# A change to a kernel

A Trainium2 kernel in raw Bass. Each change is traced through the code before it is run; then its result is given, and at the end why.

## The inputs

The reference program's inputs, by name, type and shape:

~~~text
x: float32 [8, 256, 256]
ctx_1024: float32 [8, 120, 256]
L0_attn_Wq: float32 [256, 1024]
L0_attn_Wk: float32 [256, 1024]
L0_attn_Wv: float32 [256, 1024]
L0_attn_Wo: float32 [1024, 256]
L0_attn_bo: float32 [256]
L0_xattn_Wq: float32 [256, 256]
L0_xattn_Wk: float32 [256, 256]
L0_xattn_Wv: float32 [256, 256]
L0_xattn_gru_wih: float32 [768, 256]
L0_xattn_gru_whh: float32 [768, 256]
L0_xattn_gru_bih: float32 [768]
L0_xattn_gru_bhh: float32 [768]
L0_xattn_slot_norm_w: float32 [256]
L0_xattn_input_norm_w: float32 [256]
L0_ffn_gate_w: float32 [256, 8]
L0_ffn_gate_b: float32 [8]
L0_ffn_sh_w1: float32 [256, 1024]
L0_ffn_sh_b1: float32 [1024]
L0_ffn_sh_w2: float32 [1024, 256]
L0_ffn_sh_b2: float32 [256]
L0_ffn_ew1: float32 [8, 256, 1024]
L0_ffn_eb1: float32 [8, 1024]
L0_ffn_ew2: float32 [8, 1024, 256]
L0_ffn_eb2: float32 [8, 256]
~~~

## The kernel

This version passes the check below. Parts that the changes do not touch are left out, as marked.

~~~python
import itertools
from contextlib import ExitStack
import concourse.bass as bass
from concourse import mybir
F32 = mybir.dt.float32
F16 = mybir.dt.float16
BF16 = mybir.dt.bfloat16
U32 = mybir.dt.uint32
I32 = mybir.dt.int32
ALU = mybir.AluOpType
ACT = mybir.ActivationFunctionType
AX = mybir.AxisListType.X
P = 128
WS = 64.0
# ... lines 15 to 26 left out
def decoder_layer(nc, a, out):
    PE, SC, VE, PO, SY = nc.tensor, nc.scalar, nc.vector, nc.gpsimd, nc.sync
    NB, S, D = a["x"].shape
    M = a["ctx_1024"].shape[1]
    INNER = a["L0_attn_Wq"].shape[1]
    HD = 64
    E, _, I = a["L0_ffn_ew1"].shape
    T = NB * S
    NT, DC, IC = T // P, D // P, I // P
    PAIRS = INNER // P
    ITEMS = NB * PAIRS
    DOUBLES = PAIRS // 2
    STAGES = NB * DOUBLES
    G3 = 3 * D
    GT = 512
    NG = T // GT
# ... lines 43 to 50 left out
    with top:
        def sb(ctx, name, shape, dt=F32):
            return ctx.enter_context(nc.sbuf_tensor(name, shape, dt))
        def sem(name):
            return top.enter_context(nc.semaphore(name))
        STAGED = 3
        ps = top.enter_context(nc.psum_tensor("ps", [P, 8, 512], F32))
# ... lines 58 to 128 left out
        def context_loads():
# ... lines 130 to 141 left out
            for n, (dst, src) in enumerate(loads):
                SY.dma_start(dst, src, allow_slow_non_contiguous=n >= 6).then_inc(xw_in, 16)
# ... lines 144 to 150 left out
        wst = [sb(held, f"wst{i}", [P, DC * INNER]) for i in range(4)]
        wqkv = [sb(held, f"wqkv{i}", [P, DC, 3, INNER], F16) for i in range(2)]
        wihT = part(wst[0], 0, DC * G3).rearrange("p (c n) -> p c n", c=DC)
        sqc = part(wst[1], 0, D)
        wb = part(wst[2], 0, DC * G3).rearrange("p (c n) -> p c n", c=DC)
        wa = part(wst[2], 4 * DC * G3, DC * D).rearrange("p (c n) -> p c n", c=DC)
        pnT = part(wst[3], 0, DC * NB * M).rearrange("p (c n) -> p c n", c=DC)
        wbh = [part(wst[0], 2 * DC * G3 * i, DC * G3, F16).rearrange("p (c n) -> p c n", c=DC) for i in range(2)]
        pnh = [part(wst[1], 2 * DC * NB * M * i, DC * NB * M, F16).rearrange("p (c n) -> p c n", c=DC) for i in range(2)]
        vw = [w[:, :, :, :].rearrange("p c k n -> p (c k n)").rearrange("p (b n) -> p b n", b=NB) for w in wqkv]
# ... lines 161 to 167 left out
        def prep_tensor(n):
# ... lines 169 to 171 left out
            elif n <= KEYS:
# ... lines 173 to 180 left out
            elif n < CONTEXTS:
# ... lines 182 to 187 left out
            elif n < FOLDS:
# ... lines 189 to 195 left out
            elif n < KEYS:
# ... lines 197 to 213 left out
        def prep_vector(n):
            bank = ps[:, 6, :]
            VE.wait_ge(xw_mm, n + 1)
            if n < TURNS:
# ... lines 218 to 220 left out
                src = bank if s < 2 else bank.rearrange("p (c n) -> p c n", c=DC)
                if k == 0:
                    if s == 0:
                        VE.wait_ge(w_lo, 13)
                    VE.tensor_copy(cols(wihT), src).then_inc(xw_out, 1)
                else:
                    VE.tensor_scalar(cols(whh[0]), src, WS, None, ALU.mult).then_inc(xw_hi, 1)
                    VE.wait_ge(xw_hi, s + 1)
                    VE.scalar_tensor_tensor(cols(whh[1]), src, WS, cols(whh[0]), ALU.mult,
                                            ALU.subtract).then_inc(xw_out, 1)
            elif n < CONTEXTS:
# ... lines 232 to 234 left out
            elif n < FOLDS:
# ... lines 236 to 248 left out
        def context_biases():
# ... lines 250 to 254 left out
            VE.tensor_scalar(snw[:, :], nw[:, 1, :], XSCALE * WS, None, ALU.mult).then_inc(bias_done, 1)
            VE.wait_ge(bias_done, 4)
        def context_squares(b):
            if b == 0:
                SC.wait_ge(xw_in, 16 * NLOAD)
                SC.wait_ge(w_lo, 13)
# ... lines 261 to 272 left out
        FOLDED = [(wb, wbh, r, slice(0, G3), WS) for r in range(DC)] + [
            (pnT, pnh, r, slice(k * half, (k + 1) * half), 1.0) for k in range(2) for r in range(DC)]
        FOLDED_AT = {26: (0,), 27: (1,), 28: (2,), 29: (3, 4), 30: (5,)}
        def folded_high(q):
            src, parts, r, cols, scale = FOLDED[q]
            if q == 0:
                PO.wait_ge(xw_out, FOLDS)
            PO.tensor_scalar(parts[0][:, r, cols], src[:, r, cols], scale, None, ALU.mult).then_inc(c_made, 1)
        def folded_low(q):
            src, parts, r, cols, scale = FOLDED[q]
            VE.wait_ge(c_made, 1 + q + 1)
            VE.scalar_tensor_tensor(parts[1][:, r, cols], src[:, r, cols], scale, parts[0][:, r, cols], ALU.mult,
# ... lines 285 to 287 left out
        def vw_tensor(i):
            b, k = i // 2, i % 2
            before = [q for q in range(i) if vw_bank(q) == vw_bank(i)]
            if before:
                PE.wait_ge(vw_lo, before[-1] + 1)
            elif i == 0:
                PE.wait_ge(h_out, SHARES_MADE - KEYS)
                PE.wait_ge(xw_out, KEYS + len(FOLDED))
            elif i == 1:
                PE.wait_ge(qk_out, ITEMS)
            elif i < 4:
                PE.wait_ge(pT_out, 2 * STAGES)
            else:
                PE.wait_ge(o_hi, STAGES)
                PE.wait_ge(o_lo, STAGES)
# ... lines 303 to 314 left out
        sh = [[part(wst[2 + g], 2 * DC * GT * i, DC * GT, F16).rearrange("p (c n) -> p c n", c=DC) for i in range(2)]
              for g in range(2)]
        sq = part(wst[2], 4 * DC * GT, DC * GT).rearrange("p (c n) -> p c n", c=DC)
        sqs = part(wst[3], 4 * DC * GT, GT)
# ... lines 319 to 392 left out
        w_in, x_in = loaded[0:4], loaded[4:7]
        with ExitStack() as c:
            wo = [sb(c, f"wo{i}", [P, PAIRS, D], F16) for i in range(2)]
# ... lines 396 to 398 left out
            v_sb = [sb(c, f"v{i}", [P, S // P, 2, P]) for i in range(2)]
            prob = [sb(c, f"prob{i}", [P, 4, 384]) for i in range(2)]
            pT = sb(c, "pT", [P, 4, 384])
            oT = [sb(c, f"oT{i}", [P, PAIRS, S], F16) for i in range(2)]
            nmx, den, rden = ([sb(c, f"{k}{u}", [P, 4, 2]) for u in range(2)] for k in ("nmx", "den", "rden"))
            bst = sb(c, "bst", [P, 2, 6])
            mv = sb(c, "mv", [P, 2, 2])
            ve = sb(c, "ve", [P, 2])
            rstd = sb(c, "rstd", [P, 2])
            warm = sb(c, "warm", [P, 1])
            piece = [sb(c, f"piece{u}", [P, I]) for u in range(STAGED)]
            parted = [sb(c, f"parted{u}", [P, 2 * I], F16) for u in range(STAGED)]
# ... lines 411 to 417 stand in the diff
            qk_out, v_out, masked, exped = (sem(k) for k in ("qk_out", "v_out", "masked", "exped"))
            recip, normed, pT_out, o_hi, o_lo = (
                sem(k) for k in ("recip", "normed", "pT_out", "o_hi", "o_lo"))
            y_added, y_stat, y_rstd, y_out = (sem(k) for k in ("y_added", "y_stat", "y_rstd", "y_out"))
            nc.all_engine_barrier()
            FIRST, LAST = -2, STAGES
            WARM = 16
# ... lines 425 to 434 stand in the diff
                return t[:, :, COLS[h]]
            def query_tile(t):
                return slice(0, P) if t == 0 else slice(P, 3 * P)
            def batch_ending(j):
                return j // DOUBLES - 1 if j >= DOUBLES and j % DOUBLES == 0 else None
            def batch_turned(j):
                return j // DOUBLES + X_EARLY if j % DOUBLES == 1 and j // DOUBLES + X_EARLY < NB else None
            def input_bank(b):
                return 7 if b == 0 else 6
            SHARES_FROM = 8
            def share_at(j):
                n = j - SHARES_FROM
# ... lines 447 to 452 left out
            low_shares, high_at, made = {}, {}, 0
            for j in range(LOW_FROM, STAGES):
                for place, n in enumerate(room(j)):
                    n = min(n, LOW_SHARES * PIECES - made)
                    low_shares[j, place] = range(made, made + n)
                    for q in range(PIECES):
                        if made <= LOW_SHARES * q < made + n:
                            high_at.setdefault(j - 1, []).append(q)
# ... lines 461 to 468 left out
            def piece_place(q):
                src = piece_source(q)
                return piece[q % STAGED][:, :].rearrange("p (k n) -> p k n", k=src.shape[1])
# ... lines 472 to 477 left out
            def piece_high(q):
                SC.wait_ge(p_in[q % STAGED], 16 * (q // STAGED + 1))
                if q >= STAGED:
                    SC.wait_ge(p_out[q % STAGED], 16 * (q // STAGED))
                SC.mul(piece_part(q, 0), like_part(q), WS).then_inc(p_hi, 1)
            def piece_low(n):
# ... lines 484 to 490 left out
                VE.scalar_tensor_tensor(share(piece_part(q, 1)), share(like_part(q)), WS, share(piece_part(q, 0)), ALU.mult,
# ... lines 492 to 499 left out
            def attention_sync():
                xv = a["x"].rearrange("b (t p) d -> p (b t) d", p=P)
                wv = {k: a[f"L0_attn_W{k}"].rearrange("(c p) n -> p c n", p=P) for k in "qkv"}
                into = [w[:, :].rearrange("p (c n) -> p c n", c=DC) for w in wst]
                SY.dma_start(xs[:, 0:2, :], xv[:, 0:2, :]).then_inc(x_in[0], 16)
                SY.dma_start(into[WK][:, :, COLS[0]], wv["k"][:, :, COLS[0]]).then_inc(w_in[WK], 16)
                SY.dma_start(xs[:, 2:4, :], xv[:, 2:4, :]).then_inc(x_in[1], 16)
                for h, landed in ((1, w_more), (2, w_rest)):
                    for n, k in ((WQ, "q"), (WK, "k"), (WV, "v")):
                        SY.dma_start(into[n][:, :, COLS[h]], wv[k][:, :, COLS[h]]).then_inc(landed, 16)
                SY.dma_start(wst[WO][:, :].rearrange("p (s n) -> p s n", s=PAIRS),
                             a["L0_attn_Wo"].rearrange("(s p) n -> p s n", p=P)).then_inc(w_in[WO], 16)
# ... lines 512 to 518 left out
                SY.dma_start(rows_x[0:P, :], zrow[:, :]).then_inc(zeroed, 16)
                SY.dma_start(back_y[0:P, :], zrow[:, 0:D]).then_inc(zeroed, 16)
                for q in range(PIECES + STAGED - 1):
                    if PIECES_EARLY <= q < PIECES:
                        piece_load(q)
                    if q >= STAGED - 1:
                        piece_store(q - STAGED + 1)
                for q in range(PIECES - STAGED, PIECES):
                    SY.wait_ge(p_out[q % STAGED], 16 * (q // STAGED + 1))
            def attention_loads():
                wv = {k: a[f"L0_attn_W{k}"].rearrange("(c p) n -> p c n", p=P) for k in "qkv"}
                into = [w[:, :].rearrange("p (c n) -> p c n", c=DC) for w in wst]
                SC.dma_start(into[WQ][:, :, COLS[0]], wv["q"][:, :, COLS[0]]).then_inc(w_in[WQ], 16)
# ... lines 532 to 537 stand in the diff
                    PO.wait_ge(recip, 2 * m + p + 1)
                    for h in (2 * p, 2 * p + 1):
                        for t in range(2):
                            r = query_tile(t)
                            PO.tensor_scalar(prob[u][:, h, r], prob[u][:, h, r], rden[u][:, h, t:t + 1],
                                             1.0, ALU.mult, ALU.mult).then_inc(normed, 1)
                def add_bias(b):
                    PO.wait_ge(x_turned, b + 1)
                    PO.wait_ge(bo_in, 16)
                    rows = xs[:, 2 * b:2 * b + 2, :]
                    PO.tensor_tensor(rows, rows, bo[:, :].unsqueeze(1).broadcast_to((P, 2, D)),
                                     ALU.add).then_inc(bo_added, 1)
# ... lines 550 to 555 stand in the diff
                    if 0 <= j + 1 < STAGES:
                        normalise(j + 1, 0)
                        normalise(j + 1, 1)
                    if batch_ending(j) is not None and j < LAST:
                        root(batch_ending(j))
                    if j == 8:
                        context_root()
                    for q in FOLDED_AT.get(j, ()):
                        folded_high(q)
                square_sums(0)
                root(NB - 1)
                slot_root(0)
                PO.wait_ge(zeroed, 32)
            def attention_tensor():
# ... lines 570 to 580 left out
                def turn_prob(m):
                    for p in range(2):
                        if m + 1 < STAGES:
                            PE.wait_ge(masked, 8 * (m + 1) + 4 * (p + 1))
# ... lines 585 to 590 left out
                def project_qk(n):
                    b, cols = n // PAIRS, slice(n % PAIRS * P, n % PAIRS * P + P)
                    if n >= 1:
                        PE.wait_ge(qk_out, n)
                    if n % PAIRS == 0:
                        PE.wait_ge(x_hi, b + 1)
                        PE.wait_ge(x_lo, b + 1)
                    for k in range(2):
                        if n == 0:
                            PE.wait_ge(w_lo, k + 1)
                        if n == 2:
                            PE.wait_ge(w_lo, k + 4)
                        if n == PAIRS // 2:
                            PE.wait_ge(w_lo, k + 7)
                        w = [[wqkv[h][:, ch, k, cols] for h in range(2)] for ch in range(DC)]
                        x = [[batch_xT(h, b)[:, ch, :] for h in range(2)] for ch in range(DC)]
                        mm = split_matmuls(PE, ps[:, 0, k * S:(k + 1) * S], list(zip(w, x)))
                    mm.then_inc(qk_mm, 1)
# ... lines 609 to 614 stand in the diff
                            for h in range(2):
                                r = slice(HD * h, HD * h + HD)
                                mm = PE.matmul(ps[:, 2 + 2 * p + h, query_tile(t)], qk[p][r, 0, t * P:t * P + P],
                                               qk[p][r, 1, 0:(t + 1) * P], start=True, stop=True)
                        mm.then_inc(s_mm, 1)
                def weigh_values(m):
                    PE.wait_ge(pT_out, 2 * (m + 1))
                    PE.wait_ge(v_out, min(m + 2, STAGES))
                    for p in range(2):
                        for t, key, at in ((0, 0, 0), (1, 0, P), (1, 1, 2 * P)):
                            for h in range(2):
                                r = slice(HD * h, HD * h + HD)
                                mm = PE.matmul(ps[r, 1, (2 * p + t) * P:(2 * p + t) * P + P], v_sb[m % 2][:, key, p, r],
# ... lines 628 to 630 left out
                def project_v(m):
                    b, at = m // DOUBLES, m % DOUBLES * 2 * P
                    if m == 0:
                        PE.wait_ge(w_lo, 3)
# ... lines 635 to 637 left out
                    elif m == 1:
                        PE.wait_ge(v_out, 1)
                    if m == 1:
                        PE.wait_ge(w_lo, 6)
                    if m == DOUBLES // 2:
                        PE.wait_ge(w_lo, 9)
                    for t in range(S // P):
                        x = [[batch_xT(h, b)[:, ch, t * P:t * P + P] for h in range(2)] for ch in range(DC)]
                        w = [[wqkv[h][:, ch, 2, at:at + 2 * P] for h in range(2)] for ch in range(DC)]
                        mm = split_matmuls(PE, ps[:, 1, t * 2 * P:(t + 1) * 2 * P], list(zip(x, w)))
                    mm.then_inc(v_mm, 1)
                def output_projection(m):
# ... lines 650 to 652 left out
                    if b == 0:
                        PE.wait_ge(w_lo, 10 + slot // 2)
# ... lines 655 to 657 left out
                    elif b >= 1 and slot == 0:
                        PE.wait_ge(y_added, b)
                    for t in range(2):
                        o = [[oT[h][:, s, t * P:t * P + P] for h in range(2)] for s in (slot, slot + 1)]
                        w = [[wo[h][:, s, :] for h in range(2)] for s in (slot, slot + 1)]
                        mm = split_matmuls(PE, ps[:, 7, t * D:t * D + D], list(zip(o, w)), first=slot == 0 and t == 0,
                                           last=slot == PAIRS - 2, skip_group_check=True)
# ... lines 665 to 671 left out
                for j in range(FIRST, LAST + 1):
                    if 0 <= j + 1 < STAGES:
                        scores(j + 1)
                    if 0 <= j - 1 < STAGES:
# ... lines 676 to 678 left out
                        if j == STAGES - 1:
                            prep_tensor(share_at(j))
                        weigh_values(j - 1)
                    if j + 2 < STAGES:
                        project_qk(2 * (j + 2))
                    if share_at(j) is not None and j < STAGES - 1:
# ... lines 685 to 691 left out
                    if 0 <= j < STAGES:
                        turn_prob(j)
                    if 0 <= j - 1 < STAGES:
                        output_projection(j - 1)
                    if j + 2 < STAGES:
                        project_qk(2 * (j + 2) + 1)
                    if j == FIRST:
                        turn_inputs(1)
                    if batch_turned(j) is not None:
                        PE.wait_ge(x_hi, batch_turned(j))
                        PE.wait_ge(x_lo, batch_turned(j))
                        turn_inputs(batch_turned(j))
                    if 0 <= j + 1 < STAGES:
                        project_v(j + 1)
                squares(0)
                vw_tensor(4)
                vw_tensor(5)
                vw_tensor(6)
            def attention_scalar():
                def inputs_high(b):
                    SC.wait_ge(x_turned, b + 1)
# ... lines 713 to 730 stand in the diff
                            SC.activation(at, at, ACT.Exp, bias=nmx[u][:, h, t:t + 1], scale=-1.0,
                                          accum_out=den[u][:, h, t:t + 1]).then_inc(exped, 1)
                def queries_keys(n):
                    SC.wait_ge(qk_mm, n + 1)
                    if n >= 2:
                        SC.wait_ge(s_mm, n - 1)
                    SC.mul(qk[n % 2][:, :, :], ps[:, 0, :].rearrange("p (k t) -> p k t", k=2), 1 / WS).then_inc(qk_out, 1)
                def probs_turned(m):
                    SC.wait_ge(p_turned, 2 * m + 2)
                    if m >= 1:
                        SC.wait_ge(o_mm, m)
                    SC.copy(pT[:, 2:4, :], ps[:, 4:6, 0:384]).then_inc(pT_out, 1)
                def values_out(m):
                    SC.wait_ge(v_mm, m + 1)
                    if m >= 2:
                        SC.wait_ge(o_mm, m - 1)
                    SC.mul(v_sb[m % 2][:, :, :, :], ps[:, 1, :].rearrange("p (t m n) -> p t m n", t=2, m=2),
                           1 / WS).then_inc(v_out, 1)
                def heads_high(m):
                    slot, b = 2 * (m % DOUBLES), m // DOUBLES
                    SC.wait_ge(o_mm, m + 1)
                    if b >= 1:
# ... lines 753 to 775 stand in the diff
                        probs_turned(j)
                    if SHARES <= j < 2 * SHARES:
                        context_squares(2 * (j - SHARES))
# ... lines 779 to 795 stand in the diff
                high_part(1)
                vw_high(2)
                vw_high(3)
                squared_slots(1)
                vw_high(4)
            def attention_vector():
                def inputs_low(b):
                    VE.wait_ge(x_hi, b + 1)
                    bank = input_bank(b)
                    VE.tensor_tensor(batch_xT(1, b),
                                     ps[:, bank, :].rearrange("p (c t) -> p c t", c=DC),
# ... lines 807 to 813 stand in the diff
                                            ALU.mult, ALU.subtract).then_inc(w_lo, 1)
                def masks(m, p):
                    u = m % 2
                    VE.wait_ge(s_mm, 2 * m + p + 1)
                    if p == 0 and m >= 2:
                        VE.wait_ge(p_turned, 2 * (m - 1))
                    for h in (2 * p, 2 * p + 1):
                        for t in range(2):
                            r = query_tile(t)
                            VE.tensor_tensor_reduce(prob[u][:, h, r], ps[:, 2 + h, r], mask[:, r], -SCALE, HIGHEST,
                                                    ALU.add, ALU.min, nmx[u][:, h, t:t + 1]).then_inc(masked, 1)
                def reciprocals(m, p):
# ... lines 826 to 833 left out
                def heads_low(m):
                    slot = 2 * (m % DOUBLES)
                    hi, lo = (oT[i][:, slot:slot + 2, :].rearrange("p s q -> p (s q)") for i in range(2))
                    VE.wait_ge(o_hi, m + 1)
                    VE.tensor_tensor(lo, ps[:, 1, :], hi, ALU.subtract).then_inc(o_lo, 1)
                def add_projection(b):
                    rows = xs[:, 2 * b:2 * b + 2, :]
                    VE.wait_ge(bo_added, b + 1)
                    VE.wait_ge(y_mm, SHARES * (b + 1))
                    VE.scalar_tensor_tensor(rows, ps[:, 7, :].rearrange("p (t n) -> p t n", n=D), 1 / WS, rows, ALU.mult,
# ... lines 844 to 862 left out
                weight_low(0)
                weight_low(1)
                weight_low(2)
                VE.wait_ge(const_cut, 3)
                for j in range(FIRST, LAST + 1):
                    if 0 <= j + 1 < STAGES:
                        masks(j + 1, 0)
                        masks(j + 1, 1)
                    if j == LAST:
                        vw_low(0)
                        vw_low(1)
                    for n in low_shares.get((j, 0), ()):
# ... lines 875 to 880 stand in the diff
                        probs_turned(j)
                    if 0 <= j + 1 < STAGES:
                        reciprocals(j + 1, 1)
                    if batch_ending(j - 1) is not None and j - 1 < LAST:
                        first_norm(batch_ending(j - 1))
                    share = share_at(j)
                    if share is not None and share < KEYS:
                        prep_vector(share)
                    for q in FOLDED_AT.get(j - 1, ()):
                        folded_low(q)
                    for i in LOW_AT.get(j, ()):
                        weight_low(i)
                    for n in low_shares.get((j, 1), ()):
                        piece_low(n)
                    for n in low_shares.get((j, 2), ()):
# ... lines 896 to 903 left out
                    if j == FIRST:
                        inputs_low(1)
                    if batch_turned(j) is not None:
                        inputs_low(batch_turned(j))
                    if batch_ending(j) is not None and j < LAST:
# ... lines 909 to 932 left out
        tri, earlier, lg = (mask[:, k * P:(k + 1) * P] for k in range(3))
# ... lines 934 to 937 left out
        def norm_back(g):
            PE.wait_ge(s_out, 2 * (STEPS - NG + g + 1))
            if g >= 2:
                PE.wait_ge(gate_out, g - 1)
            for t in range(TG):
                for ch in range(DC):
                    at = (t % 2) * D + ch * P
                    tr = PE.transpose(ps[:, norm_pair(g) + t // 2, at:at + P], slots[:, g, ch, t * P:t * P + P],
                                      ident[:, :])
            tr.then_inc(n_back, 1)
# ... lines 948 to 974 left out
        def norm_forth(g):
            PE.wait_ge(n_norm, TG * (g + 1))
            for ch in range(DC):
                for t in range(TG):
                    tr = PE.transpose(ps[:, norm_pair(g) + ch, t * P:t * P + P], xs[:, g * TG + t, ch * P:ch * P + P],
                                      ident[:, :])
            tr.then_inc(n_forth, 1)
# ... lines 982 to 988 left out
        def gate_cuts():
            VE.wait_ge(gate_in, 32)
            VE.tensor_scalar(gwh[0][:, :, :], gw[:, :, :], WS, None, ALU.mult).then_inc(gate_cut, 1)
            VE.wait_ge(gate_cut, 1)
            VE.scalar_tensor_tensor(gwh[1][:, :, :], gw[:, :, :], WS, gwh[0][:, :, :], ALU.mult,
                                    ALU.subtract).then_inc(gate_cut, 1)
        def norm_gate(g):
            PE.wait_ge(gate_cut, 2)
            PE.wait_ge(n_lo, g + 1)
            PE.wait_ge(n_hi, g + 1)
            for t in range(TG):
                x = [[xT[:, g, i, ch, t * P:t * P + P] for i in range(2)] for ch in range(DC)]
                w = [[gwh[i][:, ch, :] for i in range(2)] for ch in range(DC)]
                mm = split_matmuls(PE, ps[:, norm_pair(g), t * E:t * E + E], list(zip(x, w)))
            mm.then_inc(gate_mm, 1)
        def norm_logits(g):
            VE.wait_ge(gate_mm, g + 1)
            VE.scalar_tensor_tensor(lg[:, g * TG:(g + 1) * TG, :],
                                    ps[:, norm_pair(g), 0:TG * E].rearrange("p (t e) -> p t e", e=E), 1 / WS,
# ... lines 1008 to 1033 left out
        with ExitStack() as c:
# ... lines 1035 to 1062 left out
            def slots_tensor():
# ... lines 1064 to 1157 left out
                for n in range(STEPS):
                    gates_r(n, 0)
                    if n == STEPS - 1:
                        norm_forth(0)
                    if n == STEPS - 2:
                        PE.wait_ge(rr_out, STEPS)
                        PE.wait_ge(sc_out, BG * STEPS)
                        norm_back(0)
                    gates_z(n, 0)
                    if n == STEPS - 1:
                        PE.wait_ge(c_eps2, STEPS)
                        PE.wait_ge(an_out, BG * STEPS)
                        norm_back(1)
# ... lines 1171 to 1173 left out
                    if n == STEPS - 1:
                        norm_gate(0)
# ... lines 1176 to 1188 left out
            def slots_scalar():
                def sums_high(n):
# ... lines 1191 to 1193 left out
                    SC.mul(sqh[0][:, :], sqs[:, :], SQ_UP).then_inc(h_sq, 1)
# ... lines 1195 to 1199 left out
                def exponentials(n):
                    SC.wait_ge(g_neg, n + 1)
                    if n >= 1:
                        SC.wait_ge(an_out, BG * n)
                    for k in range(BG):
                        SC.activation(ex[0:M, k, :], sc[0:M, k, :], ACT.Exp, bias=gneg[0:M, k:k + 1],
                                      accum_out=gden[0:M, k:k + 1]).then_inc(g_exp, 1)
# ... lines 1207 to 1211 left out
                def gate_r(n, ch):
# ... lines 1213 to 1216 left out
                    SC.activation(tr_[:, :], ps[:, 0, :], ACT.Tanh, bias=b_tz[:, ch:ch + 1],
                                  scale=0.5 / WS).then_inc(tr_out, 1)
                def gate_z(n, ch):
# ... lines 1220 to 1223 left out
                    SC.activation(tz[:, :], ps[:, 1, :], ACT.Tanh, bias=b_tz[:, DC + ch:DC + ch + 1],
                                  scale=0.5 / WS).then_inc(tz_out, 1)
                def hidden_n(n, ch):
# ... lines 1227 to 1230 left out
                    SC.activation(hn[:, :], ps[:, 2, :], ACT.Identity, bias=bhh[:, 2 * DC + ch:2 * DC + ch + 1],
                                  scale=0.5 / WS).then_inc(hn_out, 1)
# ... lines 1233 to 1236 left out
                exponentials(0)
# ... lines 1238 to 1247 left out
                exponentials(1)
                sums_high(2)
                for n in range(STEPS):
# ... lines 1251 to 1267 left out
                    if n + 2 < STEPS:
                        exponentials(n + 2)
# ... lines 1270 to 1324 left out
            def slots_vector():
# ... lines 1326 to 1331 left out
                def scaled_scores(n):
# ... lines 1333 to 1336 left out
                    for k in range(BG):
                        VE.tensor_tensor_reduce(sc[0:M, k, :], ps[0:M, 5, k * S:(k + 1) * S],
                                                rr[0:M, k * S:(k + 1) * S], 1 / WS, LOWEST, ALU.mult, ALU.max,
# ... lines 1340 to 1369 left out
                def candidate(n, ch):
# ... lines 1371 to 1375 left out
                    VE.scalar_tensor_tensor(t2[:, :], ps[:, 3, :], 1 / WS, t1[:, :], ALU.mult,
# ... lines 1377 to 1453 left out
        with ExitStack() as c:
# ... lines 1455 to 1498 left out
            behind, places, turn_at = route(1), route(P), route(NT)
# ... lines 1500 to 1527 left out
            MS = NG * IC
            MF = MS - IC
# ... lines 1530 to 1559 left out
            def rows_turned(engine, i):
                engine.wait_ge(turned_in[i % TURNED], 16 * (i // TURNED + 1))
            BASES = (0, 1, NG - 1, 2)
            def store_base(g):
                SY.wait_ge(O_sum, BASES.index(g) + 1)
# ... lines 1565 to 1597 left out
            def number_constants():
# ... lines 1599 to 1606 left out
                for to, src in ((turn_at, turns), (places, pos), (numbers[:, 0, :], tok), (behind, far)):
                    PO.tensor_copy(to, src).then_inc(made, 1)
                PO.wait_ge(made, 16)
                PO.tensor_scalar(numbers[:, 1, :], numbers[:, 0, :], -1.0, None, ALU.mult).then_inc(made, 1)
            def ffn_pool():
                def hidden_low(m):
                    PO.wait_ge(H_hi, m + 1)
                    if m == 3:
                        PO.wait_ge(s_out, 2 * STEPS)
                    if m >= 3:
                        PO.wait_ge(O_mm, m - 2)
                    PO.tensor_tensor(hh[m % 3][1], hf[m % 2], hh[m % 3][0], ALU.subtract).then_inc(H_low, 1)
                for m in range(MF):
                    hidden_low(m)
                    if m == 0:
# ... lines 1622 to 1628 stand in the diff
                    if m in GATHER_AT:
                        PO.wait_ge(r_line, NAMED)
                        PO.wait_ge(x_stored, 16 * (STORED + 1))
                        gather(GATHER_AT.index(m))
            LOADED = 16
            first_experts = []
            READ_AT = (MF - 2, MF - 1)
            def experts_from(engine, i):
                _, values = nc.values_load_multi_w_load_instructions(
                    tile_e[0:1, i:min(i + LOADED, NTILE)], engines=(engine,), min_val=0, max_val=E - 1,
                    skip_runtime_bounds_check_because="a count of at least zero, cut at E - 1 where it is made",
                    bass_reorder=False)
                return list(values)
            def late_bank(m):
                return m % IC % 2 + (6 if m >= MF else 0)
            def low_made(m):
                return (H_low, m + 1) if m < MF else (H_late, m + 1 - MF)
            def up(m):
# ... lines 1647 to 1654 left out
                if m == MF:
                    PE.wait_ge(r_line, NAMED)
                if m == MF + 1:
# ... lines 1658 to 1673 left out
            def down(m):
# ... lines 1675 to 1684 left out
                if m == MF:
# ... lines 1686 to 1689 left out
            def ffn_tensor():
                def counts():
# ... lines 1692 to 1694 left out
                    PE.matmul(ps[:, 6, 0:P], tri, both_te, start=True, stop=False)
                    PE.matmul(ps[:, 7, 0:1], both_te, ones[:, 0:1], start=True, stop=True).then_inc(count_mm, 1)
                def before():
                    PE.wait_ge(count_out, 1)
                    PE.matmul(ps[:, 6, 0:P], cnt[:, 0:1].broadcast_to((P, P)), earlier, start=False, stop=True)
                    PE.matmul(ps[:, 7, E:2 * E], cnt[:, 0:1].broadcast_to((P, P)), same_e[:, :], start=True,
                              stop=True).then_inc(count_mm, 1)
                def rows_of(n):
                    PE.wait_ge(r_line, PARTED + 3 * (n + 1))
                    for t in range(HALF):
                        mm = PE.matmul(ps[:, 6, 0:NTILE], at_pos[n % 2][:, t, :], at_tile[n % 2][:, t, :],
                                       start=n == 0 and t == 0, stop=n == 3 and t == HALF - 1)
# ... lines 1707 to 1715 stand in the diff
                        up(m)
                    for work in beside.get(m, ()):
                        work()
                    if m >= 2:
                        down(m - 2)
                    for work in behind.get(m, ()):
                        work()
                    if m == 3:
                        norm_forth(1)
                    if m in READ_AT:
                        PE.wait_ge(r_line, TILES_KNOWN)
                        first_experts.extend(experts_from(mybir.EngineType.PE, LOADED * READ_AT.index(m)))
            def hidden(m):
# ... lines 1729 to 1731 left out
                SC.activation(hf[m % 2], ps[:, late_bank(m), :], ACT.Gelu_apprx_tanh, bias=b1s[:, m % IC:m % IC + 1],
                              scale=1 / WS).then_inc(H_gelu, 1)
# ... lines 1734 to 1737 left out
            def ffn_scalar():
                SC.wait_ge(b_in, 48)
                for m in range(MF):
                    if m in (0, 2):
                        SC.wait_ge(n_back, 2 + m // 2)
                    hidden(m)
                    if m == 1:
                        new(STEPS - 1, 1)
                    if m in (2, 4):
                        token_high(m // 2 - 1)
                    if m == 3:
                        norm_high(1)
# ... lines 1750 to 1756 stand in the diff
                    if m == 11:
                        SC.wait_ge(r_line, 2)
                        SC.activation(pe_, lg, ACT.Exp).then_inc(r_exp, 1)
                        SC.wait_ge(r_line, 7)
                        SC.activation(p2, m2, ACT.Exp).then_inc(r_exp, 1)
            def bc(t, n=E):
                return t.unsqueeze(2).broadcast_to((P, t.shape[1], n))
            BOTH = 12
            PARTED = 34
            def choose_experts():
                favour = iota_r[:, :].unsqueeze(1).broadcast_to((P, NT, E))
                VE.wait_ge(gate_out, NG)
# ... lines 1769 to 1861 left out
            def name_rows():
# ... lines 1863 to 1866 left out
                VE.tensor_scalar(empty, named, 0.0, behind[:, 0:1], ALU.is_equal, ALU.mult).then_inc(r_line, 1)
# ... lines 1868 to 1884 left out
            def shared_out(g):
                VE.wait_ge(b_in, 48)
                VE.wait_ge(O_mm, (g + 1) * IC)
                VE.scalar_tensor_tensor(
                    shared[g], ps[:, down_bank(g):down_bank(g) + 2, :].rearrange("p b (t d) -> p (b t) d", d=D),
                    1 / WS, b2s[:, :].unsqueeze(1).broadcast_to((P, TG, D)), ALU.mult, ALU.add).then_inc(O_out, 1)
# ... lines 1891 to 1902 left out
            def ffn_vector():
                for m in range(MF):
# ... lines 1905 to 1931 left out
                    if m in PART_AT:
                        part_choices(PART_AT.index(m))
# ... lines 1934 to 1949 left out
            def experts_pool():
# ... lines 1951 to 1960 left out
                PO.tensor_scalar(ident_up, ident[:, :], WS, None, ALU.mult).then_inc(made, 1)
                for i in range(2, NTILE + 6):
                    if i < NTILE:
                        if i == 2:
                            PO.wait_ge(H_low, MF - 1)
# ... lines 1966 to 1978 left out
            def experts_tensor():
# ... lines 1980 to 1992 left out
                def tile_pair(up, e_up, down, e_down):
                    if up is not None:
                        rows_turned(PE, up)
                    if down is not None:
# ... lines 1997 to 2000 left out
                    if up == 0:
                        PE.wait_ge(H_gelu, MF)
# ... lines 2003 to 2006 left out
                    for k in range(IC):
                        if up is not None and up >= 2 and k % 4 == 0:
                            PE.wait_ge(U_bias, 2 * (up - 2) + k // 4 + 1)
                        ups = up_chunk(up, e_up, k) if up is not None else iter(())
                        downs = down_chunk(down, e_down, k) if down is not None else iter(())
# ... lines 2012 to 2016 left out
                        if up is not None and k % 4 == 3:
                            last_up.then_inc(U_mm, 1)
                    if down is not None:
# ... lines 2020 to 2027 left out
                def last_downs():
                    for n in range(2):
                        for m in range(MS - 3, MS):
# ... lines 2031 to 2040 left out
                for i in range(NTILE):
# ... lines 2042 to 2045 left out
                    else:
                        up(MF + i - (NTILE - 2))
                        tile_pair(None, None, i, expert[i])
                for m in range(MF + 2, MS):
                    up(m)
                    if m - 2 < MS - 3:
# ... lines 2052 to 2054 left out
            def experts_scalar():
# ... lines 2056 to 2072 left out
                for i in range(NTILE):
# ... lines 2074 to 2077 left out
                    else:
                        hidden(MF + i - (NTILE - 2))
                weigh(NTILE - 1)
                for m in range(MF + 2, MS):
                    hidden(m)
            def experts_vector():
# ... lines 2084 to 2090 left out
                def biased(i, e):
                    u = i % 2
                    for q in range(2):
# ... lines 2094 to 2098 left out
                        VE.scalar_tensor_tensor(z, ps[:, 2 * u + q, :].rearrange("p (k t) -> p k t", k=4), 1 / WS,
# ... lines 2100 to 2104 left out
                def back(i, e):
# ... lines 2106 to 2112 left out
                    VE.scalar_tensor_tensor(yo[u][:, :], ps[:, 4 + u, D:2 * D], 1 / WS, b2e[:, bass.ds(e, 1), :].squeeze(1),
                                            ALU.mult, ALU.add).then_inc(D_out, 1)
                    VE.wait_ge(D_out, 2 * i + 1)
                    VE.scalar_tensor_tensor(yo[u][:, :], ps[:, 4 + u, 0:D], 1 / WS, yo[u][:, :], ALU.mult,
# ... lines 2117 to 2128 left out
                for i in range(NTILE):
# ... lines 2130 to 2138 left out
                    else:
                        late_low(MF + i - (NTILE - 2))
            def late_low(m):
                VE.wait_ge(H_hi, m + 1)
                VE.wait_ge(O_mm, m - 2)
                VE.tensor_tensor(hh[m % 3][1], hf[m % 2], hh[m % 3][0], ALU.subtract).then_inc(H_late, 1)
            def combine_loaded(engine, q):
                engine.wait_ge(loaded[q], 32 if q < len(w_in) + len(x_in) else 16)
            def combine_load(engine, q):
                rows = back_y[P + q * CT * P:P + (q + 1) * CT * P, :].rearrange("(t p) d -> p t d", p=P)
                engine.dma_start(xs[:, q * CT:(q + 1) * CT, :], rows).then_inc(loaded[q], 16)
# ... lines 2150 to 2160 left out
                    SY.dma_start(ov[:, q * CT:(q + 1) * CT, :], xs[:, q * CT:(q + 1) * CT, :]).then_inc(stored, 16)
                SY.wait_ge(stored, 16 * CHUNKS)
            def sums(t):
                late = t - EARLY
                return xs[:, t, :] if late < 0 else ps[:, down_bank(NG - 1) + late // 2, late % 2 * D:late % 2 * D + D]
            FOURS = EARLY // TG
            FOUR_ROOTED = 4
            def combine_vector():
                def statistics(tiles, done):
                    for t in tiles:
                        if t < EARLY and t % CT == 0:
                            combine_loaded(VE, t // CT)
                        VE.bn_stats(st3[:, t, :], sums(t)).then_inc(f_stat, 1)
# ... lines 2174 to 2185 stand in the diff
                    done = 2 * EARLY + (2 * CT + 1) * n
                    statistics(range(first, first + CT), done)
                    VE.wait_ge(f_stat, done + 2 * CT)
                    VE.tensor_scalar(ve3[:, first:first + CT], mv3[:, first:first + CT, 1], LN_EPS * WS * WS, None,
                                     ALU.add).then_inc(f_stat, 1)
                for n in range(TG // CT):
                    VE.wait_ge(f_rstd, FOUR_ROOTED * FOURS + n + 1)
                    for t in range(EARLY + CT * n, EARLY + CT * n + CT):
                        VE.tensor_scalar(xs[:, t, :], sums(t), mv3[:, t, 0:1], rs3[:, t:t + 1], ALU.subtract,
                                         ALU.mult).then_inc(f_late, 1)
            def combine_pool():
                for q in range(FOURS):
# ... lines 2198 to 2244 left out
~~~

## The check

Each version is built for the chip and then run in the instruction-level simulator with its race detector on. The run must end, and the outputs must be finite and agree with the reference within bounds. A version can fail by a data race, a semaphore race, a deadlock, NaN or inf, wrong values, a read of memory that it has not written, or a refusal by the build. The simulator fills memory that was never written with NaN and refuses most reads of bytes that still belong to an earlier tile. The race detector takes semaphore waits and drains, with what follows from them, as order. Queue order serves between TensorE's matmuls and transposes, except in the row-tile case below; on another engine it does not order a compute instruction's write after an earlier compute instruction's read, whatever the distance. It also counts as data races, when nothing orders them, two engines on one PSUM bank and 32-partition quadrant, reads included; two matmuls from different row tiles of one tiling mode into one bank and quadrant; and two Pool instructions in which different Q7 cores both read or both write the same 16 partitions, the cores being counted from each operand's start partition. A wait on an engine's compute instruction covers its earlier compute instructions. Most reads of SBUF or PSUM bytes last written under another tensor's name are refused, padding included.

## Change 1, to the kernel above

~~~diff
--- before.py
+++ after.py
@@ -411,7 +411,7 @@
             bo_in = sem("bo_in")
             p_in = [sem(f"p_in{u}") for u in range(STAGED)]
             p_hi, p_lo = sem("p_hi"), sem("p_lo")
-            w_more, w_rest, w_hi, w_lo, bo_added = sem("w_more"), sem("w_rest"), sem("w_hi"), sem("w_lo"), sem("bo_added")
+            w_more, w_hi_pool, w_rest, w_hi, w_lo, bo_added = sem("w_more"), sem("w_hi_pool"), sem("w_rest"), sem("w_hi"), sem("w_lo"), sem("bo_added")
             x_turned, x_hi, x_lo = sem("x_turned"), sem("x_hi"), sem("x_lo")
             qk_mm, v_mm, s_mm, p_turned, o_mm, y_mm = (
                 sem(k) for k in ("qk_mm", "v_mm", "s_mm", "p_turned", "o_mm", "y_mm"))
@@ -425,10 +425,11 @@
             X_EARLY = 2
             SHARES = PAIRS // 2
             WQ, WK, WV, WO = range(4)
+            HIGH_BY_POOL = (6, 7)
             COLS = (slice(0, 2 * P), slice(2 * P, 4 * P), slice(4 * P, INNER))
             CUTS = tuple((n, h) for h in range(3) for n in (WQ, WK, WV)) + tuple((WO, h) for h in range(4))
-            HIGH_AT = {-2: (3, 4), -1: (6, 7), 0: (8, 9), 1: (10,), 2: (11,), 3: (12,)}
-            LOW_AT = {-2: (3, 4), -1: (5, 6, 7), 0: (8, 9), 1: (10,), 2: (11,), 3: (12,)}
+            HIGH_AT = {-2: (3, 4), 0: (8, 9), 1: (10,), 2: (11,), 3: (12,)}
+            LOW_AT = {-2: (3, 4), 0: (8, 9), 1: (10,), 2: (11,), 3: (12,)}
             def weight_part(t, n, h):
                 if n == WO:
                     return t[:, 2 * h:2 * h + 2, :]
@@ -532,6 +533,18 @@
                 SC.dma_start(into[WV][:, :, COLS[0]], wv["v"][:, :, COLS[0]]).then_inc(w_in[WV], 16)
                 SC.wait_ge(const_fill, 4)
                 SC.activation(warm[:, :], powh[:, 0:1], ACT.Exp)
+            def weight_high(engine, i):
+                n, h = CUTS[i]
+                if n == WO or h == 0:
+                    engine.wait_ge(w_in[n], 16)
+                else:
+                    engine.wait_ge(w_more if h == 1 else w_rest, 48)
+                hi = weight_part(wqkv[0][:, :, n, :] if n < 3 else wo[0][:, :, :], n, h)
+                src = weight_part(wst[n][:, :].rearrange("p (c n) -> p c n", c=DC if n < 3 else PAIRS), n, h)
+                if engine is PO:
+                    PO.tensor_scalar(hi, src, WS, None, ALU.mult).then_inc(w_hi_pool, 1)
+                else:
+                    SC.mul(hi, src, WS).then_inc(w_hi, 1)
             def attention_pool():
                 def normalise(m, p):
                     u = m % 2
@@ -550,6 +563,8 @@
                 def root(b):
                     PO.wait_ge(y_stat, 5 * (b + 1))
                     PO.tensor_tensor(rstd[:, :], ve[:, :], powh[:, 0:2], ALU.pow).then_inc(y_rstd, 1)
+                for i in HIGH_BY_POOL:
+                    weight_high(PO, i)
                 for j in range(FIRST, LAST + 1):
                     if j >= 0 and j % DOUBLES == 0 and j // DOUBLES < NB:
                         add_bias(j // DOUBLES)
@@ -609,6 +624,8 @@
                 def scores(m):
                     if m >= 2:
                         PE.wait_ge(pT_out, 2 * (m - 1))
+                    elif m == 1:
+                        PE.wait_ge(masked, 8)
                     for p in range(2):
                         PE.wait_ge(qk_out, 2 * m + p + 1)
                         for t in range(2):
@@ -713,18 +730,9 @@
                     bank = input_bank(b)
                     SC.copy(batch_xT(0, b),
                             ps[:, bank, :].rearrange("p (c t) -> p c t", c=DC)).then_inc(x_hi, 1)
-                def weight_high(i):
-                    n, h = CUTS[i]
-                    if n == WO or h == 0:
-                        SC.wait_ge(w_in[n], 16)
-                    else:
-                        SC.wait_ge(w_more if h == 1 else w_rest, 48)
-                    hi = wqkv[0][:, :, n, :] if n < 3 else wo[0][:, :, :]
-                    src = wst[n][:, :].rearrange("p (c n) -> p c n", c=DC if n < 3 else PAIRS)
-                    SC.mul(weight_part(hi, n, h), weight_part(src, n, h), WS).then_inc(w_hi, 1)
-                def exponentials(m, p):
+                def exponentials(m, heads):
                     u = m % 2
-                    for h in (2 * p, 2 * p + 1):
+                    for h in heads:
                         SC.wait_ge(masked, 8 * m + 2 * (h + 1))
                         for t in range(2):
                             at = prob[u][:, h, query_tile(t)]
@@ -753,23 +761,31 @@
                         SC.wait_ge(y_mm, (b - 1) * SHARES + slot // 2 + 1)
                     SC.copy(oT[0][:, slot:slot + 2, :].rearrange("p s q -> p (s q)"), ps[:, 1, :]).then_inc(o_hi, 1)
                 inputs_high(0)
-                weight_high(0)
-                weight_high(1)
-                weight_high(2)
+                weight_high(SC, 0)
+                weight_high(SC, 1)
+                weight_high(SC, 2)
                 for j in range(FIRST, LAST + 1):
                     if 0 <= j < STAGES:
                         values_out(j)
-                    if 0 <= j + 1 < STAGES:
-                        exponentials(j + 1, 0)
+                    for q in high_at.get(j - 1, ()):
+                        piece_high(q)
+                    if j + 1 == 0:
+                        exponentials(0, (0,))
+                        queries_keys(2)
+                        exponentials(0, (1, 2))
+                        queries_keys(3)
+                        exponentials(0, (3,))
+                    elif 0 < j + 1 < STAGES:
+                        exponentials(j + 1, (0, 1))
                     if j == LAST:
                         vw_high(0)
                         vw_high(1)
                     if 0 <= j - 1 < STAGES:
                         heads_high(j - 1)
-                    if j <= 0:
+                    if j in (FIRST, 0):
                         queries_keys(2 * (j + 2))
-                    if 0 <= j + 1 < STAGES:
-                        exponentials(j + 1, 1)
+                    if 0 < j + 1 < STAGES:
+                        exponentials(j + 1, (2, 3))
                     if 0 < j < STAGES - 2:
                         queries_keys(2 * (j + 2))
                     if 0 <= j < STAGES:
@@ -779,17 +795,15 @@
                         context_squares(2 * (j - SHARES) + 1)
                     if share_at(j) is not None and share_at(j) >= KEYS:
                         prep_scalar(share_at(j), 6)
-                    if j + 2 < STAGES:
+                    for i in HIGH_AT.get(j, ()):
+                        weight_high(SC, i)
+                    if j + 2 < STAGES and j != -1:
                         queries_keys(2 * (j + 2) + 1)
-                    for i in HIGH_AT.get(j, ()):
-                        weight_high(i)
-                    for q in high_at.get(j, ()):
-                        piece_high(q)
                     if j == LAST - 1:
                         high_part(0)
                     if j == FIRST:
                         inputs_high(1)
-                        weight_high(5)
+                        weight_high(SC, 5)
                     if batch_turned(j) is not None:
                         inputs_high(batch_turned(j))
                 squared_slots(0)
@@ -807,7 +821,10 @@
                                      batch_xT(0, b), ALU.subtract).then_inc(x_lo, 1)
                 def weight_low(i):
                     n, h = CUTS[i]
-                    VE.wait_ge(w_hi, i + 1)
+                    if i in HIGH_BY_POOL:
+                        VE.wait_ge(w_hi_pool, HIGH_BY_POOL.index(i) + 1)
+                    else:
+                        VE.wait_ge(w_hi, i + 1 - sum(k < i for k in HIGH_BY_POOL))
                     hi, lo = ((w[:, :, n, :] for w in wqkv) if n < 3 else (w[:, :, :] for w in wo))
                     src = wst[n][:, :].rearrange("p (c n) -> p c n", c=DC if n < 3 else PAIRS)
                     VE.scalar_tensor_tensor(weight_part(lo, n, h), weight_part(src, n, h), WS, weight_part(hi, n, h),
@@ -875,6 +892,10 @@
                         piece_low(n)
                     if 0 <= j + 1 < STAGES:
                         reciprocals(j + 1, 0)
+                    if j == -1:
+                        weight_low(5)
+                        weight_low(6)
+                        weight_low(7)
                     if 0 <= j - 1 < STAGES:
                         heads_low(j - 1)
                     if 0 <= j < STAGES:
@@ -1622,7 +1643,7 @@
                         difference(STEPS - 1, 1)
                     if m == 3:
                         norm_root(2)
-                    if m == 5:
+                    if m == 6:
                         norm_root(3)
                     if m == 11:
                         number_constants()
@@ -1707,9 +1728,9 @@
                     mm.then_inc(hot_mm, 1)
                 both_te = both.rearrange("p t e -> p (t e)")
                 beside = {1: [lambda: norm_back(2)],
-                          8: [lambda: norm_gate(2), lambda: norm_forth(3)],
-                          10: [lambda: norm_gate(3)]}
-                behind = {5: [lambda: norm_gate(1)], 6: [lambda: norm_back(3), lambda: norm_forth(2)], 12: [counts], 13: [before],
+                          8: [lambda: norm_gate(2)]}
+                behind = {5: [lambda: norm_gate(1)], 6: [lambda: norm_back(3), lambda: norm_forth(2)],
+                          9: [lambda: norm_forth(3)], 10: [lambda: norm_gate(3)], 12: [counts], 13: [before],
                           16: [lambda: rows_of(0)], 17: [lambda: rows_of(1)], 18: [lambda: rows_of(2)], 19: [lambda: rows_of(3)]}
                 for m in range(MF + 2):
                     if m < MF:
@@ -1750,7 +1771,7 @@
                     if m == 6:
                         norm_high(2)
                         token_high(2)
-                    if m == 8:
+                    if m == 9:
                         norm_high(3)
                         token_high(3)
                         token_high(4)
@@ -2174,12 +2195,12 @@
                     VE.wait_ge(f_stat, done + len(tiles))
                     for t in tiles:
                         VE.bn_aggr(mv3[:, t, :], st3[:, t, :]).then_inc(f_stat, 1)
-                for m in range(MF + 2, MS - 1):
+                for m in range(MF + 2, MS - 2):
                     late_low(m)
                 for q in range(FOURS):
                     statistics(range(TG * q, TG * q + TG), 2 * TG * q)
-                    if q == 0:
-                        late_low(MS - 1)
+                    if q < 2:
+                        late_low(MS - 2 + q)
                 for n in range(TG // CT):
                     first = EARLY + CT * n
                     VE.wait_ge(O_mm, MS - 2 + n)
~~~

### Trace

1. Hunks in order.
- New semaphore `w_hi_pool`.
- `HIGH_BY_POOL = (6, 7)`; `HIGH_AT` loses 6, 7 and `LOW_AT` loses 5, 6, 7 at j = -1.
- `weight_high(engine, i)` moves out to a shared function, with a Pool form.
- Pool runs cuts 6 and 7 before its loop.
- `scores(1)` gains `masked >= 8` (banks 2 to 5).
- Scalar: `exponentials` takes a head list; `piece_high` moves from the end of j to the start of j+1; j = -1 is interleaved; odd `queries_keys` follows `weight_high`.
- `weight_low` uses new thresholds; cuts 5, 6, 7 run earlier within Vector's j = -1.
- FFN: `norm_root(3)` 5 to 6; `norm_forth(3)` beside 8 to behind 9; `norm_gate(3)` beside 10 to behind 10; `norm_high(3)` and token parts 3, 4 move 8 to 9.
- Combine: `late_low(MS-2)` and `late_low(MS-1)` are placed after statistics 0 and 1.

2. Do the split counters still name the right cut? Scalar's order is 0, 1, 2, 3, 4, 5, 8, 9, 10, 11, 12, so `w_hi` ends at 11. `weight_low(5)` waits 6, which is cut 5. `weight_low(8)` waits 9 - 2 = 7, which is cut 8. `weight_low(12)` waits 11. Cuts 6 and 7 wait `w_hi_pool` 1 and 2. Each semaphore has one incrementing engine. Every printed outside reader uses `w_lo`, whose order remains 0 to 12 and whose total remains 13, so `w_lo, 13` still holds. Whether an omitted line waits on `w_hi` is not visible.

3. Pool operand: `PO.tensor_scalar(hi, src, WS, None, ALU.mult)` reads fp32 SBUF and writes F16 SBUF, with no PSUM. Both sides are `[P, DC, INNER-4P]` through `weight_part`. Bytes of `wst[WQ]` and `wst[WK]` come from the `w_rest` DMAs. Three DMAs at 16 make 48, and the wait is for all 48, so no partial count is trusted. Cut 6 is Q and cut 7 is K, disjoint from each other and from Scalar's cuts. PE reads `wqkv[0]` after `w_lo` 7 or 8, which follows Vector's wait on `w_hi_pool`. Later reuse of `wst[0]` waits `w_lo, 13`, covering Pool's reads too.

4. Can Pool, stopped on `w_rest`, close a cycle? SY issues those DMAs with no printed wait before them. Pool's first obligation after that is `normalise(0, 0)`. No cycle.

5. j = -2 on Scalar: `queries_keys(0)`, highs 3 and 4, `queries_keys(1)`, `inputs_high(1)`, high 5. PE runs `project_qk(0)`, then `project_qk(1)` after `qk_out` 1, then `turn_inputs(1)`. Highs 3 and 4 need only `w_more` 48. It runs through.

6. j = -1. PE: `scores(0)` on `qk_out` 1, 2; `project_qk(2)` on `w_lo` 4, 5 (Vector's j = -2); `project_qk(3)` on `qk_out` 3; `project_v(0)` on `w_lo` 3. Scalar: head 0 needs `masked` 2; `queries_keys(2)` needs `qk_mm` 3 and `s_mm` 1; heads 1, 2 need `masked` 4, 6; `queries_keys(3)` needs `qk_mm` 4, `s_mm` 2; head 3 needs `masked` 8. Vector issues all `masks(0)` first, so these are met. `reciprocals(0, 0)` then needs heads 0 and 1, available after `queries_keys(2)`, which asks nothing of lows 5 to 7. Lows 5, 6, 7 then wait on work that never waits on Vector's later items.

7. With `queries_keys(3)` ahead of head 3, could `scores(1)` overwrite bank 5 while `masks(0, 1)` reads it? `qk_out` 4 alone no longer implies all masks. The added `elif m == 1: PE.wait_ge(masked, 8)` covers 2 p × 2 h × 2 t = 8 instructions exactly. For m >= 2 the `pT_out` wait follows `turn_prob(m-2)`, which itself waits `masked` 8(m-1)+4(p+1). Overwriting `qk[0]` by `queries_keys(2)` is held by `s_mm` 1. These banks are ordered.

8. j = 0: `project_qk(4)` asks `w_lo` 7, 8 if PAIRS is 8; both come from Vector's j = -1. Scalar does highs 8, 9 before `queries_keys(5)`, needing only DMAs. At j = 1 `output_projection(0)` asks `w_lo` 10, made in Vector's j = 0. `project_v(1)` asks 6. All are earlier stages.

9. `piece_high`: key j-1 is now executed at j, before `exponentials(j+1)`. Vector's `piece_low` at (j, 0) follows only `masks(j+1)`, which needs `scores(j+1)` and the previous stage. Before it Scalar has only `values_out(j)`, fed by `project_v(j)` in PE's j-1. The wait `p_out` for q-3 comes later than before relative to Vector, so it is easier to meet. The last key is at most STAGES-2, run at STAGES-1 at the latest, within the loop. No piece is lost.

10. FFN. Does Pool at m = 6 block PE? `hidden_low(6)` needs `H_hi` 7 and `O_mm` 4. `norm_back(3)` is behind 6, following `down(4)` (which needs `H_low` 5, already made), so the statistics for root 3 can exist. `down(6)` at PE 8 uses `H_low` 7, issued before the root. `down(7)` at 9 needs `H_low` 8, after the root, which depends on `norm_back(3)` at 6. No cycle appears.

11. `norm_forth(3)` behind 9 waits `n_norm` 4·TG; Scalar's `norm_high(3)` at 9 follows `hidden(9)`, fed by `up(9)`. `norm_gate(3)` behind 10 waits `n_hi`, `n_lo` 4. Pair 3's writes come in the order back, forth, gate as before. The question is `down(8)`, now ahead of `norm_gate(3)`: if IC is 8 it starts group 1 and may wait on Vector's `shared_out(0)`; were `norm_logits(3)` earlier in Vector's queue, that would be a cycle. The body of `down` and Vector's loop are left out, so this stays open and no printed line shows the failure.

12. `counts` behind 12 writes banks 6, 7 after the gates; `choose_experts` waits `gate_out, NG`, and that gate matmul at 10 still precedes 12.

13. Combine: the loop covers MF+2 to MS-3, then MS-2, MS-1, provided FOURS is at least 2. `H_late` order is unchanged. `down(MS-4)` needs the low part of MS-4, still in the loop. `late_low(MS-1)` waits `O_mm` MS-3, and PE reaches that with `down(MS-4)`. Scalar's `hidden(MS-1)` has no printed need for the low of MS-2. The `O_mm, MS-2+n` wait follows both lows. `f_stat` counts are untouched.

14. Forecast: the counters, operands and bank orders all close on printed lines. The riskiest new access is `scores(1)` over banks that `masks(0)` reads, closed by `PE.wait_ge(masked, 8)`. The remaining doubt is a deadlock around `norm_gate(3)` behind `down(8)`, whose deciding lines are absent. A pass is the likelier outcome.

Verdict before the run: it passes the check (chance of passing: 75 in 100).

### Result

The version passed the check. It also gave the right result on a Trainium2 chip.

## Why change 1 passed

A near version failed with a data race:

~~~text
PsumBankConflict: PSUM bank conflict (core 0): PE WRITE(ps) and the earlier DVE READ(ps) both use PSUM bank 3, partitions 0-31, and nothing orders them: the earlier instruction is DVE instruction #15 and engine PE is only synchronized with DVE instructions through #12.
[cut]
~~~

From that version to this one:

~~~diff
--- before.py
+++ after.py
@@ -625,4 +625,6 @@
                     if m >= 2:
                         PE.wait_ge(pT_out, 2 * (m - 1))
+                    elif m == 1:
+                        PE.wait_ge(masked, 8)
                     for p in range(2):
                         PE.wait_ge(qk_out, 2 * m + p + 1)
~~~

The weak place is stage 0 on Scalar. `exponentials(0, (0,))` waits only for `masked` 2, and `queries_keys(2)` then raises `qk_out` to 3. That count admits the p = 0 matmuls of `scores(1)`, which write banks 2 and 3, while Vector may still read bank 3 for head 1. In the same way `qk_out` 4 follows only `masked` 6, so bank 5 is exposed too.

Before the change, `queries_keys(2)` stood after heads 0 and 1 (`masked` 4) and `queries_keys(3)` after all four (`masked` 8), so `qk_out` carried the protection. Now `elif m == 1: PE.wait_ge(masked, 8)` does: 2 × 2 × 2 reads. For m >= 2 the `pT_out` wait follows `turn_prob(m - 2)`, whose last printed wait is `masked` 8m.

The near version lacks only those two lines. Its message names a PE write and a DVE read on bank 3, with PE ordered through DVE #12 but not #15. Likely the read is a head 1 mask and the write is in `scores(1)`; the message names neither function. The rule comes from the message and the PSUM page: two engines on one bank and quadrant need an order.

The trace in hindsight. The forecast was right. Step 7 decided it: it found that the moved `queries_keys` no longer implies all masks, and counted the added wait as 8. Step 7 is incomplete: it asks only about bank 5 through `qk_out` 4, while the near run met bank 3, exposed first by `qk_out` 3 after `masked` 2. The same wait closes both. Step 11 left a possible cycle open, resting on the left-out body of `down` and Vector's loop; the pass shows that none occurs. Step 2's doubt about an unseen wait on `w_hi` and step 13's condition that FOURS is at least 2 also rested on unseen lines; the run met no fault there.

To carry over. When a producer is moved ahead of part of the work whose waits its semaphore used to imply, recount for each consumer which reads of each PSUM bank that semaphore still covers, the first count as well as the last.
